# A change to a kernel

A Trainium2 kernel in raw Bass. Each change is traced through the code before it is run; then its result is given, and at the end why.

## The inputs

From the reference program:

~~~python
kernel_name = 'mk_adj_resnorm_d2_adj_256_4e2169'
~~~

The reference program's inputs, by name, type and shape:

~~~text
x: float32 [8, 2048, 256]
adj: int32 [8, 2048, 2048]
L0_gnn_W: float32 [512, 256]
L0_gnn_b: float32 [256]
L1_gnn_W: float32 [4, 256, 64]
L1_gnn_a_src: float32 [4, 5, 64]
L1_gnn_a_dst: float32 [4, 5, 64]
L1_gnn_bias: float32 [4, 64]
L1_gnn_ln_gamma: float32 [4, 64]
L1_gnn_ln_beta: float32 [4, 64]
~~~

## The kernel

This version passes the check below. Parts that the changes do not touch are left out, as marked.

~~~python
from contextlib import ExitStack
import concourse.bass as bass
from concourse import mybir
ALU = mybir.AluOpType
ACT = mybir.ActivationFunctionType
AX = mybir.AxisListType
F32 = mybir.dt.float32
F16 = mybir.dt.float16
BF16 = mybir.dt.bfloat16
I32 = mybir.dt.int32
U32 = mybir.dt.uint32
U8 = mybir.dt.uint8
P = 128
B, N, C = 8, 2048, 256
HEADS, HO = 4, 64
HW = HO + 1
S = 25
JT = N // P
TILES = B * JT
QT = 4
IB = QT * P
QUADS = TILES // QT
BQ = JT // QT
RING = 6
WORD = 16
WORDS = N // WORD
WPT = P // WORD
NIB = 4
TOP = 32
CH = 5
# ... lines 31 to 46 stand in the diff
        return here[0]
    def wait(self, sem, count):
        if count(self.last) <= 0:
            return
        assert count(self.first) > 0
        self.eng.wait_ge(sem, count(self.q))
def run_quads(eng, step):
# ... lines 54 to 67 stand in the diff
    return quad.q + (u + ahead) // QT, (u + ahead) % QT
class Chain:
    def __init__(self, eng, sem):
        self.eng, self.sem, self.n = eng, sem, 0
    def then(self, instruction):
        self.n += 1
        instruction.then_inc(self.sem, 1)
        self.eng.wait_ge(self.sem, self.n)
# ... lines 76 to 86 stand in the diff
            return ctx.enter_context(nc.sbuf_tensor(name, shape, dt))
        def ps(name, shape, dt):
            return ctx.enter_context(nc.psum_tensor(name, shape, dt))
        def sem(name):
            return ctx.enter_context(nc.semaphore(name))
        id16 = sb("id16", [P, P], F16)
        id32 = sb("id32", [P, P], F32)
        pack = sb("pack", [P, WPT], BF16)
        wordkey = sb("wordkey", [P, WORDS], F32)
# ... lines 96 to 102 stand in the diff
        wcat = sb("wcat", [P, 2, C + 2 * HEADS], F32)
        bias_b = sb("bias_b", [P, C], F32)
        gamma_b = sb("gamma_b", [P, C], F32)
        beta_b = sb("beta_b", [P, C], F32)
        eps0 = sb("eps0", [P, 1], F32)
        eps1 = sb("eps1", [P, 1], F32)
        rowbase = sb("rowbase", [P, TILES], F32)
        adj_sb = sb("adj_sb", [P, N], I32)
        mask_sb = sb("mask_sb", [P, N], F16)
        stage = sb("stage", [P, JT, P], BF16)
        maskT = sb("maskT", [P, RING * JT, IB], U8)
        key_a = sb("key_a", [P, WORDS], F32)
        key_b = sb("key_b", [P, WORDS], F32)
        top = sb("top", [P, TOP], F32)
        topi = sb("topi", [P, TOP], I32)
        part = sb("part", [P, TOP, NIB], I32)
        high = sb("high", [P, TOP], I32)
        value = sb("value", [P, TOP, NIB], F32)
        pad = sb("pad", [P, S], F32)
        lim = [sb(f"lim{p}", [P, 2], F32) for p in range(2)]
        idx = [sb(f"idx{p}", [P, S], U32) for p in range(2)]
        rows = sb("rows", [P, CH, CR * C], F32)
        cmax = sb("cmax", [P, CH, C], F32)
        agg = sb("agg", [P, C], F32)
        xt = [sb(f"xt{p}", [P, C], F32) for p in range(2)]
        xaT = sb("xaT", [P, 4, P], F32)
        r0 = sb("r0", [P, C], F32)
        st0 = sb("st0", [P, 6], F32)
# ... lines 131 to 169 stand in the diff
        s_x = [sem(f"s_xin{p}") for p in range(2)]
        s_mask = sem("s_mask")
# ... lines 172 to 175 left out
        s_keyread = sem("s_keyread")
        s_topk = sem("s_topk")
        s_idx = sem("s_idx")
        s_rows = [sem(f"s_rows{c}") for c in range(CH)]
        s_rfree = sem("s_rfree")
# ... lines 181 to 185 left out
        s_r0 = sem("s_r0")
        s_late = sem("s_late")
# ... lines 188 to 217 stand in the diff
                  (gamma_b[:], gamma.rearrange("h e -> (h e)").partition_broadcast(P)),
                  (beta_b[:], beta.rearrange("h e -> (h e)").partition_broadcast(P)),
                  (rowbase[:], c_base),
                  (dst[:, 0, :].rearrange("p (h e) -> p h e", h=HEADS), a_src[:, 0, :].partition_broadcast(P)),
                  (dst[:, 1, :].rearrange("p (h e) -> p h e", h=HEADS), a_dst[:, 0, :].partition_broadcast(P)),
                  (wcat[:, 0, 0:C].rearrange("p (h e) -> p h e", h=HEADS), w1.rearrange("h (c p) e -> p c h e", p=P)[:, 0]),
                  (wcat[:, 1, 0:C].rearrange("p (h e) -> p h e", h=HEADS), w1.rearrange("h (c p) e -> p c h e", p=P)[:, 1])]
# ... lines 225 to 227 left out
        def _(sp):
            for dst_ap, src in consts:
                sp.dma_start(dst_ap, src).then_inc(s_const, 16)
            sp.dma_start(adj_sb[:], adj_rows[0:P, :]).then_inc(s_adj, 16)
            def step(quad, u):
                s, p = QT * quad.q + u, u % 2
                if quad.on(u, -1):
                    quad.wait(s_mask, lambda q: QT * q + u + 1)
                    sp.dma_start(adj_sb[:], adj_rows[bass.ds((s + 1) * P, P), :]).then_inc(s_adj, 16)
                if quad.on(u, 0):
# ... lines 238 to 256 stand in the diff
                if not quad.on(u, 0):
                    return
                p = u % 2
                quad.wait(s_idx, lambda q: QT * q + u + 1)
                for c in range(CH):
                    quad.wait(s_rfree, lambda q: CH * (QT * q + u) + c + 1)
                    pool.sem_inc(s_go_pool, 1)
                    for r in range(CR):
                        k = c * CR + r
                        nc.gpsimd.indirect_dma_start(
                            rows[:, c, r * C:(r + 1) * C], None, x_rows,
                            bass.IndirectOffsetOnAxis(ap=idx[p][:, k:k + 1], axis=0)).then_inc(s_rows[c], 16)
            run_quads(pool, step)
        @block.scalar
        def _(act):
            act.wait_ge(s_const, CONST)
            act.wait_ge(s_setup, 1)
            def transposed(quad, u, g_of):
                qg, ug = after(quad, u, g_of)
                for hf in range(2):
                    quad.wait(s_T, lambda q: 2 * (QT * q + u + g_of) + hf + 1)
                    quad.wait(s_key, lambda q: QT * q + u + g_of)
                    src = pT[hf][:, :].rearrange("p (j i) -> p j i", i=P)
                    nc.scalar.activation(stage[:, hf * HALF:(hf + 1) * HALF, :], src, ACT.Copy).then_inc(s_stage, 1)
# ... lines 281 to 348 stand in the diff
            dve.wait_ge(s_const, CONST)
            for c in range(2):
                for k in range(2):
                    nc.vector.tensor_tensor(r0[:], wcat[:, c, 0:C], dst[:, k, :], ALU.mult).then_inc(s_wa, 1)
                    dve.wait_ge(s_wa, 4 * c + 2 * k + 1)
                    nc.vector.tensor_reduce(wcat[:, c, C + HEADS * k:C + HEADS * (k + 1)],
                                            r0[:].rearrange("p (h e) -> p h e", h=HEADS), axis=AX.X, op=ALU.add).then_inc(s_wa, 1)
                    dve.wait_ge(s_wa, 4 * c + 2 * k + 2)
            nc.vector.memset(r0[:, 0:1], 0.0).then_inc(s_blk, RING)
            nc.vector.memset(r0[:, 1:2], 0.0).then_inc(s_setup, 1)
            def top32(ch):
                a, b = key_a, key_b
                for k in range(0, TOP, 8):
                    ch.then(nc.vector.max(top[:, k:k + 8], a[:]))
# ... lines 363 to 392 stand in the diff
                                                bitmask[:].unsqueeze(1).to_broadcast([P, TOP, NIB]), ALU.bitwise_and))
                ch.then(nc.vector.tensor_tensor(value[:], high[:].unsqueeze(2).to_broadcast([P, TOP, NIB]),
                                                colkey[:].unsqueeze(1).to_broadcast([P, TOP, NIB]), ALU.add))
                ch.then(nc.vector.scalar_tensor_tensor(a3, part[:], 0.0, value[:], ALU.is_gt, ALU.mult))
                top32(ch)
                nc.vector.tensor_scalar(lim[p][:, 0:1], top[:, S:S + 1], 0.0, -BIG, ALU.is_gt, ALU.mult)
                nc.vector.tensor_scalar(lim[p][:, 1:2], top[:, 0:1], 0.0, BIG, ALU.is_gt, ALU.mult)
# ... lines 400 to 433 stand in the diff
                nc.vector.tensor_reduce(cmax[:, c, :], rows[:, c, :].rearrange("p (r f) -> p f r", f=C),
                                        axis=AX.X, op=ALU.max).then_inc(s_rfree, 1)
            def aggregate(quad, u):
                quad.wait(s_rfree, lambda q: CH * (QT * q + u + 2))
                quad.wait(s_xaT, lambda q: QT * q + u)
                ch = Chain(dve, s_maxc)
# ... lines 440 to 514 stand in the diff
            pe.wait_ge(s_const, CONST)
            pe.wait_ge(s_setup, 1)
            def transpose_mask(quad, u, g_of):
                quad.wait(s_mask, lambda q: QT * q + u + g_of + 1)
                for hf in range(2):
                    quad.wait(s_ring, lambda q: 2 * (QT * q + u + g_of - 1) + hf + 1)
                    for j in range(HALF):
                        jt = hf * HALF + j
                        last = nc.tensor.transpose(pT[hf][:, j * P:(j + 1) * P], mask_sb[:, jt * P:(jt + 1) * P], id16[:])
# ... lines 524 to 551 stand in the diff
                last.then_inc(s_xaT, 1)
                quad.wait(s_xaE, lambda q: QT * q + u)
                for c in range(4):
                    nc.tensor.matmul(p_lin, xaT[:, c, :], w0_sb[:, c, :], start=(c == 0), stop=False)
                nc.tensor.matmul(p_lin, ones_row[:], b0_sb[:], start=False, stop=True).then_inc(s_lin, 1)
            def product1(quad, u):
# ... lines 558 to 564 stand in the diff
                    nc.tensor.matmul(p_h, x1T[:, c, :], wcat[:, c, :], start=(c == 0), stop=(c == 1))
# ... lines 566 to 600 stand in the diff
    import numpy as np
# ... lines 602 to 610 stand in the diff
        "id32": (np.eye(P, dtype=np.float32), F32),
        "pack": (pack, BF16),
        "wordkey": (rows((WORDS - 1 - np.arange(WORDS)) * 2.0 ** WORD, np.float32), F32),
# ... lines 614 to 620 stand in the diff
        'L1_gnn_ln_gamma', 'L1_gnn_ln_beta']
_OUTS = [((B, N, C), 'float32')]
# ... lines 623 to 645 left out
~~~

## The check

Each version is built for the chip and then run in the instruction-level simulator with its race detector on. The run must end, and the outputs must be finite and agree with the reference within bounds. A version can fail by a data race, a semaphore race, a deadlock, NaN or inf, wrong values, a read of memory that it has not written, or a refusal by the build. The simulator fills memory that was never written with NaN and refuses most reads of bytes that still belong to an earlier tile.

## Change 1, to the kernel above

~~~diff
--- before.py
+++ after.py
@@ -31,16 +31,16 @@
 CR = S // CH
 HALF = JT // 2
 UNITS = JT * 2
+US = UNITS // QT
 UVB = 4
 BIG = 3.0e38
 FIN = QT * (BQ + 1)
-CHUNK_AFTER = [0, 2, 4, 5, 7]
 LN0_EPS = 1e-5
 HEAD_EPS = 1e-6
 LEAK = 0.01
 class Quad:
     def __init__(self, eng, q, first, last):
-        self.eng, self.q, self.first, self.last = eng, q, first, last
+        self.eng, self.q, self.first, self.last, self.par = eng, q, first, last, first // BQ % 2
     def on(self, u, lag):
         here = [0 <= QT * q + u - lag < TILES for q in (self.first, self.last)]
         assert here[0] == here[1]
@@ -54,14 +54,27 @@
     def quad(q, first, last):
         for u in range(QT):
             step(Quad(eng, q, first, last), u)
-    for a, b in ((0, 1), (1, BQ), (BQ, BQ + 1), (BQ + 1, BQ + 2), (BQ + 2, QUADS - 1), (QUADS - 1, QUADS),
-                 (QUADS, QUADS + 1), (QUADS + 1, QUADS + BQ), (QUADS + BQ, QUADS + BQ + 1),
-                 (QUADS + BQ + 1, QUADS + BQ + 2)):
-        if b == a + 1:
-            quad(a, a, a)
-        else:
-            with eng.Fori(a, b) as q:
-                quad(q, a, b - 1)
+    def loop(a, b):
+        with eng.Fori(a, b) as q:
+            quad(q, a, b - 1)
+    quad(0, 0, 0)
+    loop(1, BQ - 1)
+    quad(BQ - 1, BQ - 1, BQ - 1)
+    quad(BQ, BQ, BQ)
+    quad(BQ + 1, BQ + 1, BQ + 1)
+    loop(BQ + 2, 2 * BQ)
+    with eng.Fori(1, B // 2 - 1) as pair:
+        for par in range(2):
+            with eng.Fori(0, BQ) as k:
+                quad(pair * (2 * BQ) + (k + par * BQ), (2 + par) * BQ, (B - 4 + par + 1) * BQ - 1)
+    loop(QUADS - 2 * BQ, QUADS - BQ)
+    loop(QUADS - BQ, QUADS - 1)
+    quad(QUADS - 1, QUADS - 1, QUADS - 1)
+    quad(QUADS, QUADS, QUADS)
+    loop(QUADS + 1, QUADS + BQ - 1)
+    quad(QUADS + BQ - 1, QUADS + BQ - 1, QUADS + BQ - 1)
+    quad(QUADS + BQ, QUADS + BQ, QUADS + BQ)
+    quad(QUADS + BQ + 1, QUADS + BQ + 1, QUADS + BQ + 1)
 def projected(quad, u):
     return QT * quad.q + u - 1 if QT * quad.first + u <= TILES + 1 else TILES
 def after(quad, u, ahead):
@@ -76,11 +89,14 @@
     def end(self):
         self.eng.sem_clear(self.sem)
 def layers_program(nc, x, adj, w0, b0, w1, a_src, a_dst, bias1, gamma, beta,
-                   c_id16, c_id32, c_pack, c_wordkey, c_nib, c_mask, c_col, c_sel, c_base, out):
+                   c_id16, c_id32, c_pack, c_wordkey, c_nib, c_mask, c_col, c_base, out):
     x_rows = x.rearrange("b n c -> (b n) c")
     adj_rows = adj.rearrange("b n m -> (b n) m")
     out_rows = out.rearrange("b n c -> (b n) c")
-    x1_dram = nc.dram_tensor("x1_dram", (B * N, C), F32).ap()
+    xh_dram = nc.dram_tensor("xh_dram", (B * N, 2 * C), F32).ap()
+    r_dram = nc.dram_tensor("r_dram", (HEADS, B * N), F32).ap()
+    xh_blocks = xh_dram.rearrange("(m i p) c -> p (m i) c", i=QT, p=P)
+    out_blocks = out_rows.rearrange("(m i p) c -> p (m i) c", i=QT, p=P)
     ctx = ExitStack()
     with ctx:
         def sb(name, shape, dt):
@@ -96,7 +112,6 @@
         nibkey = sb("nibkey", [P, NIB], F32)
         bitmask = sb("bitmask", [P, NIB], I32)
         colkey = sb("colkey", [P, NIB], F32)
-        sel = sb("sel", [HEADS, HEADS, P], F32)
         w0_sb = sb("w0_sb", [P, 4, C], F32)
         b0_sb = sb("b0_sb", [1, C], F32)
         ones_row = sb("ones_row", [1, P], F32)
@@ -131,39 +146,37 @@
         mv0 = sb("mv0", [P, 2], F32)
         sd0 = sb("sd0", [P, 1], F32)
         rs0 = sb("rs0", [P, 1], F32)
-        x1 = [sb(f"x1_{p}", [P, C], F32) for p in range(2)]
+        xh = [sb(f"xh{p}", [P, 2, C], F32) for p in range(2)]
         x1T = sb("x1T", [P, 2, P], F32)
         hs = sb("hs", [P, 2 * JT, HEADS, HW], F32)
-        esT = sb("esT", [HEADS, RING * IB], F32)
-        bj = sb("bj", [P, 2 * JT, HEADS], F32)
-        dj = sb("dj", [P, 2 * JT, HEADS], F32)
-        ndj = sb("ndj", [P, 2 * JT, HEADS], F32)
-        rb = sb("rb", [P, HEADS, IB], F32)
+        qj = sb("qj", [P, 2 * JT, HEADS], F32)
+        dj = sb("dj", [P, HEADS], F32)
+        er = [sb(f"er{p}", [HEADS, P], F32) for p in range(2)]
+        rb = sb("rb", [P, 2, HEADS, IB], F32)
         uv = [sb(f"uv{k}", [P, 2, IB], F32) for k in range(UVB)]
+        sT = sb("sT", [HW, HEADS, IB], F32)
         rden = sb("rden", [P, QT, HEADS], F32)
         dst = sb("dst", [P, QT, C], F32)
-        x1r = [sb(f"x1r{p}", [P, C], F32) for p in range(2)]
-        oh = sb("oh", [P, C], F32)
-        sth = sb("sth", [P, HEADS, 6], F32)
-        mvh = sb("mvh", [P, HEADS, 2], F32)
-        sdh = sb("sdh", [P, HEADS], F32)
-        rsh = sb("rsh", [P, HEADS], F32)
-        stf = sb("stf", [P, 6], F32)
-        mvf = sb("mvf", [P, 2], F32)
+        xr = sb("xr", [P, QT, C], F32)
+        sth = sb("sth", [P, QT * HEADS, 6], F32)
+        mvh = sb("mvh", [P, QT * HEADS, 2], F32)
+        sdh = sb("sdh", [P, QT * HEADS], F32)
+        rsh = sb("rsh", [P, QT * HEADS], F32)
+        stf = sb("stf", [P, QT, 6], F32)
+        mvf = sb("mvf", [P, QT, 2], F32)
+        sdf = sb("sdf", [P, QT], F32)
+        rsf = sb("rsf", [P, QT], F32)
         r1 = sb("r1", [P, 1], F32)
-        sdf = sb("sdf", [P, 1], F32)
-        rsf = sb("rsf", [P, 1], F32)
-        outb = [sb(f"outb{p}", [P, C], F32) for p in range(2)]
         acc = [ps(f"acc{i}", [P, 512], F32) for i in range(QT)]
         pT = [ps(f"pT{i}", [P, HALF * P], F16) for i in range(2)]
         pA = ps("pA", [P, 512], F32)
         pB = ps("pB", [P, 512], F32)
         p_lin, p_key = pB[:, 0:C], pB[:, 384:384 + WORDS]
         p_h = pB[:, 0:C + 2 * HEADS]
+        p_ed = pB[:, C + HEADS:C + 2 * HEADS]
         p_x1T, p_es = pA[:, 0:2 * P], pA[0:HEADS, 2 * P:3 * P]
         s_const = sem("s_const")
         s_go_pool = sem("s_go_pool")
-        s_go_pe = sem("s_go_pe")
         s_setup = sem("s_setup")
         s_wa = sem("s_wa")
         s_adj = sem("s_adj")
@@ -188,30 +201,34 @@
         s_mv0 = sem("s_mv0")
         s_sd0 = sem("s_sd0")
         s_x1 = sem("s_x1")
-        s_x1st = [sem(f"s_x1store{p}") for p in range(2)]
+        s_xhst = [sem(f"s_xhst{p}") for p in range(2)]
+        s_rst = [sem(f"s_rst{p}") for p in range(2)]
         s_x1T = sem("s_x1T")
         s_x1E = sem("s_x1E")
         s_h = sem("s_h")
         s_proj = sem("s_proj")
         s_ed = sem("s_ed")
-        s_es = sem("s_es")
         s_rb = sem("s_rb")
         s_v = sem("s_v")
         s_u = sem("s_u")
         s_pe = sem("s_pe")
         s_blk = sem("s_blk")
+        s_sT = sem("s_sT")
+        s_back = sem("s_back")
         s_accfree = sem("s_accfree")
         s_norm = sem("s_norm")
-        s_x1r = [sem(f"s_x1load{p}") for p in range(2)]
+        s_hload = sem("s_hload")
+        s_hused = sem("s_hused")
+        s_x1load = sem("s_x1load")
         s_fin = sem("s_fin")
         s_mvh = sem("s_mvh")
         s_sdh = sem("s_sdh")
         s_mvf = sem("s_mvf")
         s_sdf = sem("s_sdf")
         s_out = sem("s_out")
-        s_st = [sem(f"s_st{p}") for p in range(2)]
+        s_st = sem("s_st")
         consts = [(id16[:], c_id16), (id32[:], c_id32), (pack[:], c_pack), (wordkey[:], c_wordkey),
-                  (nibkey[:], c_nib), (bitmask[:], c_mask), (colkey[:], c_col), (sel[:], c_sel),
+                  (nibkey[:], c_nib), (bitmask[:], c_mask), (colkey[:], c_col),
                   (w0_sb[:], w0.rearrange("(c p) o -> p c o", p=P)),
                   (b0_sb[:], b0.rearrange("(a n) -> a n", a=1)),
                   (bias_b[:], bias1.rearrange("h e -> (h e)").partition_broadcast(P)),
@@ -238,19 +255,34 @@
                     quad.wait(s_r0, lambda q: QT * q + u - 1)
                     sp.dma_start(xt[p][:], x_rows[bass.ds(s * P, P), :]).then_inc(s_x[p], 16)
                 if quad.on(u, 2):
-                    quad.wait(s_x1, lambda q: QT * q + u - 1)
-                    sp.dma_start(x1_dram[bass.ds((s - 2) * P, P), :], x1[p][:]).then_inc(s_x1st[p], 16)
-                if quad.on(u, FIN):
-                    quad.wait(s_out, lambda q: QT * q + u - FIN - 1)
-                    quad.wait(s_x1st[p], lambda q: 16 * (2 * q + (u - FIN) // 2 + 1))
-                    sp.dma_start(x1r[p][:], x1_dram[bass.ds((s - FIN) * P, P), :]).then_inc(s_x1r[p], 16)
-                if quad.on(u, FIN + 1):
-                    quad.wait(s_out, lambda q: QT * q + u - FIN)
-                    sp.dma_start(out_rows[bass.ds((s - FIN - 1) * P, P), :], outb[1 - p][:]).then_inc(s_st[1 - p], 16)
+                    quad.wait(s_proj, lambda q: QT * q + u - 1)
+                    sp.dma_start(xh_dram[bass.ds((s - 2) * P, P), :], xh[p][:].rearrange("p a c -> p (a c)")).then_inc(s_xhst[p], 16)
+                    sp.dma_start(r_dram[:, bass.ds((s - 2) * P, P)], er[p][:]).then_inc(s_rst[p], 16)
+                if u == QT - 1 and quad.on(u, QT * BQ - QT):
+                    m = quad.q - BQ + 1
+                    for o in range(2):
+                        quad.wait(s_rst[o], lambda q: 32 * (q - BQ + 2))
+                    quad.wait(s_v, lambda q: UNITS * (q - BQ))
+                    dst_rb = rb[:, bass.ds(m % 2, 1), :, :].rearrange("p a h i -> p (a h) i")
+                    src_rb = r_dram[:, bass.ds(m * IB, IB)].partition_broadcast(P)
+                    sp.dma_start(dst_rb, src_rb).then_inc(s_rb, 16)
+                fin = quad.on(u, FIN)
+                if u == 0 and quad.on(u, FIN + QT):
+                    quad.wait(s_out, lambda q: q - BQ - 1)
+                    sp.dma_start(out_blocks[:, bass.ds((quad.q - BQ - 2) * QT, QT), :], xr[:]).then_inc(s_st, 16)
+                if fin and u == 0:
+                    quad.wait(s_st, lambda q: 16 * (q - BQ - 1))
+                    for o in range(2):
+                        quad.wait(s_xhst[o], lambda q: 32 * (q - BQ))
+                    sp.dma_start(xr[:], xh_blocks[:, bass.ds((quad.q - BQ - 1) * QT, QT), C:2 * C]).then_inc(s_hload, 16)
+                if fin and u == 2:
+                    quad.wait(s_hused, lambda q: q - BQ)
+                    sp.dma_start(xr[:], xh_blocks[:, bass.ds((quad.q - BQ - 1) * QT, QT), 0:C]).then_inc(s_x1load, 16)
             run_quads(sp, step)
+            sp.wait_ge(s_st, 16 * QUADS)
             for p in range(2):
-                sp.wait_ge(s_st[p], 16 * TILES // 2)
-                sp.wait_ge(s_x1st[p], 16 * TILES // 2)
+                sp.wait_ge(s_xhst[p], 16 * TILES // 2)
+                sp.wait_ge(s_rst[p], 16 * TILES // 2)
         @block.gpsimd
         def _(pool):
             def step(quad, u):
@@ -281,68 +313,74 @@
                     quad.wait(s_blk, lambda q: q + (u + g_of) // QT + 1)
                     nc.scalar.activation(maskT[:, bass.ds(qg % RING * JT + hf * HALF, HALF), ug * P:(ug + 1) * P],
                                          src, ACT.Copy).then_inc(s_ring, 1)
-            def relu_units(quad, u, part):
-                par = (quad.q - BQ) // BQ % 2 * JT
-                for n in range(part * 4, part * 4 + 4):
-                    jt, hh, k = QT * u + n // 2, n % 2, n % UVB
-                    quad.wait(s_pe, lambda q: UNITS * (q - BQ) + 8 * u + n - UVB + 1)
-                    for i in range(2):
-                        h = 2 * hh + i
-                        last = nc.scalar.activation(uv[k][:, i, :], rb[:, h, :], ACT.Relu,
-                                                    bias=ndj[:, bass.ds(par + jt, 1), h], scale=bj[:, bass.ds(par + jt, 1), h])
-                    last.then_inc(s_v, 1)
+            def scaled(quad, u, n):
+                jt, hh, k = QT * u + n // 2, n % 2, n % UVB
+                quad.wait(s_pe, lambda q: UNITS * (q - BQ) + US * u + n - UVB + 1)
+                for i in range(2):
+                    h = 2 * hh + i
+                    last = nc.scalar.activation(uv[k][:, i, :], rb[:, bass.ds(quad.q % 2, 1), h, :].rearrange("p a i -> p (a i)"),
+                                                ACT.Copy, scale=qj[:, (1 - quad.par) * JT + jt, h:h + 1])
+                last.then_inc(s_v, 1)
+            def scaled_units(quad, u, a, b):
+                if quad.on(u, QT * BQ):
+                    for n in range(a, b):
+                        scaled(quad, u, n)
             def step(quad, u):
-                s, p = QT * quad.q + u, u % 2
-                if quad.on(u, -1):
-                    transposed(quad, u, 1)
-                att = quad.on(u, QT * BQ)
-                if att and u == 0:
-                    for h in range(HEADS):
-                        quad.wait(s_es, lambda q: HEADS * (q - BQ) + h + 1)
-                        nc.scalar.activation(rb[:, h, :], pA[:, :], ACT.Exp, scale=1.0 - LEAK).then_inc(s_rb, 1)
-                    act.wait_ge(s_rb, HEADS * (quad.q - BQ + 1))
+                if quad.on(u, QT * BQ):
+                    act.wait_ge(s_proj, projected(quad, u))
+                    if u == 0:
+                        quad.wait(s_rb, lambda q: 16 * (q - BQ + 1))
                 if quad.on(u, 1):
                     quad.wait(s_xaT, lambda q: QT * q + u)
                     quad.wait(s_lin, lambda q: QT * q + u - 1)
                     nc.scalar.activation(xaT[:, :, :], pA[:, :].rearrange("p (c i) -> p c i", c=4), ACT.Copy).then_inc(s_xaE, 1)
-                if att:
-                    act.wait_ge(s_proj, projected(quad, u))
-                    relu_units(quad, u, 0)
+                if u == 0 and quad.on(u, FIN):
+                    quad.wait(s_pe, lambda q: UNITS * (q - BQ))
+                    quad.wait(s_back, lambda q: q - BQ - 1)
+                    for h in range(HEADS):
+                        last = nc.scalar.activation(sT[:, h, :], acc[h][0:HW, :], ACT.Copy)
+                    last.then_inc(s_sT, 1)
+                scaled_units(quad, u, 0, 1)
+                if quad.on(u, -1):
+                    transposed(quad, u, 1)
+                scaled_units(quad, u, 1, 3)
                 if quad.on(u, 1):
                     quad.wait(s_mv0, lambda q: QT * q + u)
                     nc.scalar.activation(sd0[:], mv0[:, 1:2], ACT.Sqrt, bias=eps0[:]).then_inc(s_sd0, 1)
-                if att:
-                    relu_units(quad, u, 1)
+                if u == 2 and quad.on(u, FIN):
+                    quad.wait(s_mvh, lambda q: q - BQ)
+                    nc.scalar.activation(sdh[:], mvh[:, :, 1], ACT.Sqrt, bias=eps1[:]).then_inc(s_sdh, 1)
+                scaled_units(quad, u, 3, 5)
                 if quad.on(u, 1):
                     project(quad, u)
-                if quad.on(u, FIN):
-                    quad.wait(s_mvh, lambda q: QT * q + u - FIN + 1)
-                    nc.scalar.activation(sdh[:, :], mvh[:, :, 1], ACT.Sqrt, bias=eps1[:]).then_inc(s_sdh, 1)
-                    quad.wait(s_mvf, lambda q: QT * q + u - FIN + 1)
-                    nc.scalar.activation(sdf[:], mvf[:, 1:2], ACT.Sqrt, bias=eps0[:]).then_inc(s_sdf, 1)
+                scaled_units(quad, u, 5, 8)
+                if u == 3 and quad.on(u, FIN):
+                    quad.wait(s_mvf, lambda q: q - BQ)
+                    nc.scalar.activation(sdf[:], mvf[:, :, 1], ACT.Sqrt, bias=eps0[:]).then_inc(s_sdf, 1)
             def project(quad, u):
+                p = (u - 1) % 2
                 qg, ug = after(quad, u, -1)
                 quad.wait(s_x1T, lambda q: QT * q + u)
                 nc.scalar.activation(x1T[:, :, :], p_x1T.rearrange("p (c i) -> p c i", c=2), ACT.Copy).then_inc(s_x1E, 1)
                 quad.wait(s_h, lambda q: QT * q + u)
                 quad.wait(s_pe, lambda q: UNITS * (q + (u - 1) // QT - BQ))
+                quad.wait(s_rst[p], lambda q: 16 * (2 * q + (u - 1) // 2))
                 t = qg // BQ % 2 * JT + qg % BQ * QT + ug
-                hcopy = nc.scalar.activation(hs[:, bass.ds(t, 1), :, 0:HO],
-                                             pB[:, 0:C].rearrange("p (t h e) -> p t h e", t=1, h=HEADS), ACT.Copy)
-                hcopy.then_inc(s_ed, 1)
-                nc.scalar.activation(esT[:, bass.ds(qg % RING * IB + ug * P, P)], p_es, ACT.Copy).then_inc(s_ed, 1)
-                ed = pB[:, C + HEADS:C + 2 * HEADS]
-                nc.scalar.activation(bj[:, bass.ds(t, 1), :], ed.unsqueeze(1), ACT.Exp).then_inc(s_ed, 1)
-                nc.scalar.activation(dj[:, bass.ds(t, 1), :], ed.unsqueeze(1), ACT.Exp, scale=LEAK).then_inc(s_ed, 1)
-                quad.wait(s_ed, lambda q: 4 * (QT * q + u))
-                nc.scalar.activation(ndj[:, bass.ds(t, 1), :], dj[:, bass.ds(t, 1), :], ACT.Copy, scale=-1.0).then_inc(s_proj, 1)
+                nc.scalar.activation(dj[:], p_ed, ACT.Exp, scale=LEAK).then_inc(s_ed, 1)
+                nc.scalar.activation(qj[:, bass.ds(t, 1), :], p_ed.unsqueeze(1), ACT.Exp, scale=1.0 - LEAK)
+                nc.scalar.activation(er[p][:], p_es, ACT.Exp, scale=1.0 - LEAK)
+                nc.scalar.activation(xh[p][:, 1, :], pB[:, 0:C], ACT.Copy)
+                quad.wait(s_ed, lambda q: QT * q + u)
+                nc.scalar.activation(hs[:, bass.ds(t, 1), :, HO], dj[:].unsqueeze(1), ACT.Copy)
+                for h in range(HEADS):
+                    last = nc.scalar.activation(hs[:, bass.ds(t, 1), h, 0:HO], pB[:, h * HO:(h + 1) * HO].unsqueeze(1), ACT.Copy,
+                                                scale=dj[:, h:h + 1])
+                last.then_inc(s_proj, 1)
             quad0 = Quad(act, 0, 0, 0)
             transposed(quad0, 0, 0)
             run_quads(act, step)
         @block.vector
         def _(dve):
-            for t in range(2 * JT):
-                nc.vector.memset(hs[:, t, :, HO:HW], 1.0)
             nc.vector.memset(ones_row[:], 1.0)
             nc.vector.memset(eps0[:], LN0_EPS)
             nc.vector.memset(eps1[:], HEAD_EPS).then_inc(s_rfree, CH)
@@ -363,30 +401,32 @@
                     if k + 8 < TOP:
                         ch.then(nc.vector.match_replace(b[:], top[:, k:k + 8], a[:], 0.0))
                         a, b = b, a
-            def early(quad, u, g_of):
-                p = (u + g_of) % 2
-                g = QT * quad.q + u + g_of
+            def mask(quad, u, g_of):
                 quad.wait(s_adj, lambda q: 16 * (QT * q + u + g_of + 1))
                 quad.wait(s_T, lambda q: 2 * (QT * q + u + g_of))
                 nc.vector.tensor_scalar(mask_sb[:], adj_sb[:], 0.0, None, ALU.not_equal).then_inc(s_mask, 1)
+            a3, b3 = (k[:].rearrange("p (t n) -> p t n", n=NIB) for k in (key_a, key_b))
+            def search_words(quad, u, g_of, ch):
                 quad.wait(s_key, lambda q: QT * q + u + g_of + 1)
-                ch = Chain(dve, s_topk)
                 ch.then(nc.vector.scalar_tensor_tensor(key_b[:], p_key, 0.0, wordkey[:], ALU.is_gt, ALU.mult))
                 ch.then(nc.vector.tensor_tensor(key_a[:], p_key, key_b[:], ALU.add))
                 nc.vector.memset(pad[:, 0:1], 0.0).then_inc(s_keyread, 1)
                 top32(ch)
+            def search_nibbles(ch):
                 ch.then(nc.vector.tensor_copy(topi[:], top[:]))
                 nc.vector.tensor_scalar(high[:], topi[:], 10, (WORDS - 1) << 6, ALU.logical_shift_right, ALU.bitwise_and)
                 for n in range(NIB):
                     last = nc.vector.tensor_scalar(part[:, :, n], topi[:], WORD - NIB * (n + 1), 15,
                                                    ALU.logical_shift_right, ALU.bitwise_and)
                 ch.then(last)
-                a3, b3 = (k[:].rearrange("p (t n) -> p t n", n=NIB) for k in (key_a, key_b))
                 ch.then(nc.vector.tensor_tensor(value[:], high[:].unsqueeze(2).to_broadcast([P, TOP, NIB]),
                                                 nibkey[:].unsqueeze(1).to_broadcast([P, TOP, NIB]), ALU.add))
                 ch.then(nc.vector.scalar_tensor_tensor(b3, part[:], 0.0, value[:], ALU.is_gt, ALU.mult))
                 ch.then(nc.vector.tensor_tensor(a3, part[:], b3, ALU.add))
                 top32(ch)
+            def search_columns(quad, u, g_of, ch):
+                p = (u + g_of) % 2
+                g = QT * quad.q + u + g_of
                 ch.then(nc.vector.tensor_copy(topi[:], top[:]))
                 nc.vector.tensor_scalar(high[:], topi[:], 2, N - NIB, ALU.logical_shift_right, ALU.bitwise_and)
                 ch.then(nc.vector.tensor_tensor(part[:], topi[:].unsqueeze(2).to_broadcast([P, TOP, NIB]),
@@ -400,34 +440,30 @@
                 ch.then(nc.vector.tensor_scalar(pad[:], top[:, 0:S], 0.0, top[:, 0:1], ALU.is_equal, ALU.mult))
                 ch.then(nc.vector.tensor_tensor(pad[:], pad[:], top[:, 0:S], ALU.add))
                 ch.then(nc.vector.tensor_scalar(pad[:], pad[:], 1.0, -1.0, ALU.max, ALU.mult))
-                ch.then(nc.vector.tensor_scalar(idx[p][:], pad[:], rowbase[:, bass.ds(g, 1)], None, ALU.add))
-                nc.vector.memset(pad[:, 0:1], 0.0).then_inc(s_idx, 1)
+                nc.vector.tensor_scalar(idx[p][:], pad[:], rowbase[:, bass.ds(g, 1)], None, ALU.add).then_inc(s_idx, 1)
                 ch.end()
-            def late(quad, u):
+            def residual(quad, u, ch):
                 p = (u - 1) % 2
                 quad.wait(s_lin, lambda q: QT * q + u)
                 nc.vector.scalar_tensor_tensor(r0[:], p_lin, 0.0, xt[p][:], ALU.max, ALU.add).then_inc(s_r0, 1)
                 quad.wait(s_r0, lambda q: QT * q + u)
-                ch = Chain(dve, s_late)
                 ch.then(nc.vector.bn_stats(st0[:], r0[:]))
                 ch.then(nc.vector.bn_aggr(mv0[:], st0[:]))
                 nc.vector.memset(r1[:], 0.0).then_inc(s_mv0, 1)
+            def norm0(quad, u, ch):
+                p = (u - 1) % 2
                 quad.wait(s_sd0, lambda q: QT * q + u)
                 ch.then(nc.vector.reciprocal(rs0[:], sd0[:]))
                 ch.end()
-                quad.wait(s_x1st[p], lambda q: 16 * (2 * q + (u - 1) // 2))
+                quad.wait(s_xhst[p], lambda q: 16 * (2 * q + (u - 1) // 2))
                 quad.wait(s_x1T, lambda q: QT * q + u - 2)
-                nc.vector.tensor_scalar(x1[p][:], r0[:], mv0[:, 0:1], rs0[:], ALU.subtract, ALU.mult).then_inc(s_x1, 1)
+                nc.vector.tensor_scalar(xh[p][:, 0, :], r0[:], mv0[:, 0:1], rs0[:], ALU.subtract, ALU.mult).then_inc(s_x1, 1)
             def masked(quad, u, n):
-                par = (quad.q - BQ) // BQ % 2 * JT
-                jt, hh, k = QT * u + n // 2, n % 2, n % UVB
-                quad.wait(s_v, lambda q: UNITS * (q - BQ) + 8 * u + n + 1)
-                m = maskT[:, bass.ds((quad.q - BQ) % RING * JT + jt, 1), :].rearrange("p a i -> p (a i)")
-                for i in range(2):
-                    last = nc.vector.scalar_tensor_tensor(uv[k][:, i, :], uv[k][:, i, :],
-                                                          dj[:, bass.ds(par + jt, 1), 2 * hh + i], m, ALU.add, ALU.mult)
-                last.then_inc(s_u, 1)
-                if u == QT - 1 and n == 7:
+                jt, k = QT * u + n // 2, n % UVB
+                quad.wait(s_v, lambda q: UNITS * (q - BQ) + US * u + n + 1)
+                m = maskT[:, bass.ds((quad.q - BQ) % RING * JT + jt, 1), :].to_broadcast([P, 2, IB])
+                nc.vector.scalar_tensor_tensor(uv[k][:], uv[k][:], 1.0, m, ALU.max, ALU.mult).then_inc(s_u, 1)
+                if u == QT - 1 and n == US - 1:
                     nc.vector.memset(r1[:], 0.0).then_inc(s_blk, 1)
             def maximum(quad, u, c):
                 quad.wait(s_rows[c], lambda q: 16 * CR * (QT * q + u + 1))
@@ -440,75 +476,115 @@
                 ch.then(nc.vector.tensor_reduce(agg[:], cmax[:].rearrange("p c f -> p f c"), axis=AX.X, op=ALU.max))
                 nc.vector.tensor_scalar(agg[:], agg[:], lim[u % 2][:, 0:1], lim[u % 2][:, 1:2], ALU.max, ALU.min).then_inc(s_agg, 1)
                 ch.end()
-            def norm(quad):
-                quad.wait(s_pe, lambda q: UNITS * (q - BQ))
+            def divide(quad):
+                quad.wait(s_back, lambda q: q - BQ)
+                quad.wait(s_out, lambda q: q - BQ - 1)
                 ch = Chain(dve, s_norm)
+                sums = [a[:, 0:HEADS * HW].rearrange("p (h e) -> p h e", h=HEADS) for a in acc]
                 for i in range(QT):
-                    sums = acc[i][:, 0:HEADS * HW].rearrange("p (h e) -> p h e", h=HEADS)
-                    last = nc.vector.reciprocal(rden[:, i, :], sums[:, :, HO])
+                    last = nc.vector.reciprocal(rden[:, i, :], sums[i][:, :, HO])
                 ch.then(last)
                 for i in range(QT):
-                    sums = acc[i][:, 0:HEADS * HW].rearrange("p (h e) -> p h e", h=HEADS)
-                    last = nc.vector.tensor_tensor(dst[:, i, :].rearrange("p (h e) -> p h e", h=HEADS), sums[:, :, 0:HO],
+                    last = nc.vector.tensor_tensor(dst[:, i, :].rearrange("p (h e) -> p h e", h=HEADS), sums[i][:, :, 0:HO],
                                                    rden[:, i, :].unsqueeze(2).to_broadcast([P, HEADS, HO]), ALU.mult)
                 ch.then(last)
                 ch.end()
                 nc.vector.memset(r1[:], 0.0).then_inc(s_accfree, 1)
+            heads = dst[:].rearrange("p i (h e) -> p (i h) e", h=HEADS)
+            def per_head(a):
+                return a.unsqueeze(2).to_broadcast([P, QT * HEADS, HO])
+            def per_column(a):
+                return a[:].unsqueeze(1).to_broadcast([P, QT, C])
             def finish(quad, u):
-                p = u % 2
-                m = quad.q - BQ - 1
-                t = m // BQ % 2 * JT + m % BQ * QT + u
                 ch = Chain(dve, s_fin)
-                quad.wait(s_out, lambda q: QT * q + u - FIN)
-                oh3 = oh[:].rearrange("p (h e) -> p h e", h=HEADS)
-                def per_head(a):
-                    return a.unsqueeze(2).to_broadcast([P, HEADS, HO])
-                ch.then(nc.vector.tensor_tensor(oh[:], dst[:, u, :], bias_b[:], ALU.add))
-                ch.then(nc.vector.scalar_tensor_tensor(oh3, oh3, 0.0, hs[:, bass.ds(t, 1), :, 0:HO].rearrange("p a h e -> p (a h) e"),
-                                                       ALU.max, ALU.add))
-                for h in range(HEADS):
-                    last = nc.vector.bn_stats(sth[:, h, :], oh3[:, h, :])
-                ch.then(last)
-                for h in range(HEADS):
-                    last = nc.vector.bn_aggr(mvh[:, h, :], sth[:, h, :])
-                ch.then(last)
-                nc.vector.memset(r1[:], 0.0).then_inc(s_mvh, 1)
-                ch.then(nc.vector.tensor_tensor(oh3, oh3, per_head(mvh[:, :, 0]), ALU.subtract))
-                quad.wait(s_sdh, lambda q: QT * q + u - FIN + 1)
-                ch.then(nc.vector.reciprocal(rsh[:], sdh[:]))
-                ch.then(nc.vector.tensor_tensor(oh3, oh3, per_head(rsh[:]), ALU.mult))
-                ch.then(nc.vector.tensor_tensor(oh[:], oh[:], gamma_b[:], ALU.mult))
-                ch.then(nc.vector.tensor_tensor(oh[:], oh[:], beta_b[:], ALU.add))
-                quad.wait(s_x1r[p], lambda q: 16 * (2 * q + (u - FIN) // 2 + 1))
-                ch.then(nc.vector.tensor_tensor(oh[:], oh[:], x1r[p][:], ALU.add))
-                ch.then(nc.vector.bn_stats(stf[:], oh[:]))
-                ch.then(nc.vector.bn_aggr(mvf[:], stf[:]))
-                nc.vector.memset(r1[:], 0.0).then_inc(s_mvf, 1)
-                quad.wait(s_sdf, lambda q: QT * q + u - FIN + 1)
+                if u == 1:
+                    ch.then(nc.vector.tensor_tensor(dst[:], dst[:], per_column(bias_b), ALU.add))
+                    quad.wait(s_hload, lambda q: 16 * (q - BQ))
+                    ch.then(nc.vector.scalar_tensor_tensor(dst[:], dst[:], 0.0, xr[:], ALU.max, ALU.add))
+                    nc.vector.memset(r1[:], 0.0).then_inc(s_hused, 1)
+                    for h in range(QT * HEADS):
+                        last = nc.vector.bn_stats(sth[:, h, :], heads[:, h, :])
+                    ch.then(last)
+                    for h in range(QT * HEADS):
+                        last = nc.vector.bn_aggr(mvh[:, h, :], sth[:, h, :])
+                    ch.then(last)
+                    nc.vector.memset(r1[:], 0.0).then_inc(s_mvh, 1)
+                if u == 2:
+                    ch.then(nc.vector.tensor_tensor(heads, heads, per_head(mvh[:, :, 0]), ALU.subtract))
+                    quad.wait(s_sdh, lambda q: q - BQ)
+                    ch.then(nc.vector.reciprocal(rsh[:], sdh[:]))
+                    ch.then(nc.vector.tensor_tensor(heads, heads, per_head(rsh[:]), ALU.mult))
+                    ch.then(nc.vector.tensor_tensor(dst[:], dst[:], per_column(gamma_b), ALU.mult))
+                    ch.then(nc.vector.tensor_tensor(dst[:], dst[:], per_column(beta_b), ALU.add))
+                if u == 3:
+                    quad.wait(s_x1load, lambda q: 16 * (q - BQ))
+                    ch.then(nc.vector.tensor_tensor(dst[:], dst[:], xr[:], ALU.add))
+                    for i in range(QT):
+                        last = nc.vector.bn_stats(stf[:, i, :], dst[:, i, :])
+                    ch.then(last)
+                    for i in range(QT):
+                        last = nc.vector.bn_aggr(mvf[:, i, :], stf[:, i, :])
+                    ch.then(last)
+                    nc.vector.memset(r1[:], 0.0).then_inc(s_mvf, 1)
+                if u > 0:
+                    ch.end()
+            def finish_rows(quad):
+                ch = Chain(dve, s_fin)
+                quad.wait(s_sdf, lambda q: q - BQ)
                 ch.then(nc.vector.reciprocal(rsf[:], sdf[:]))
-                quad.wait(s_st[p], lambda q: 16 * (2 * q + (u - FIN) // 2))
-                nc.vector.tensor_scalar(outb[p][:], oh[:], mvf[:, 0:1], rsf[:], ALU.subtract, ALU.mult).then_inc(s_out, 1)
+                for i in range(QT):
+                    last = nc.vector.tensor_scalar(xr[:, i, :], dst[:, i, :], mvf[:, i, 0:1], rsf[:, i:i + 1], ALU.subtract, ALU.mult)
+                last.then_inc(s_out, 1)
                 ch.end()
             def step(quad, u):
-                if u == 0 and quad.on(u, FIN):
-                    norm(quad)
-                if quad.on(u, -1):
-                    early(quad, u, 1)
-                if quad.on(u, 1):
-                    late(quad, u)
-                att, gather = quad.on(u, QT * BQ), quad.on(u, 0)
-                if att:
-                    dve.wait_ge(s_proj, projected(quad, u))
-                for n in range(8):
+                ahead, behind, att, gather, fin = (quad.on(u, lag) for lag in (-1, 1, QT * BQ, 0, FIN))
+                search, later = Chain(dve, s_topk), Chain(dve, s_late)
+                def units(*ns):
                     if att:
-                        masked(quad, u, n)
-                    if gather and n in CHUNK_AFTER:
-                        maximum(quad, u, CHUNK_AFTER.index(n))
+                        for n in ns:
+                            masked(quad, u, n)
+                def maxima(*cs):
+                    if gather:
+                        for c in cs:
+                            maximum(quad, u, c)
+                if ahead:
+                    mask(quad, u, 1)
+                units(0)
+                if fin and u == 0:
+                    divide(quad)
+                if behind:
+                    residual(quad, u, later)
+                units(1)
+                if ahead:
+                    search_words(quad, u, 1, search)
+                if behind:
+                    norm0(quad, u, later)
+                units(2)
+                if ahead:
+                    search_nibbles(search)
+                maxima(0)
+                units(3)
+                if ahead:
+                    search_columns(quad, u, 1, search)
+                maxima(1)
+                units(4)
+                if fin:
+                    finish(quad, u)
+                maxima(2)
+                units(5)
+                maxima(3)
+                units(6)
+                maxima(4)
                 if gather:
                     aggregate(quad, u)
-                if quad.on(u, FIN):
-                    finish(quad, u)
-            early(Quad(dve, 0, 0, 0), 0, 0)
+                if fin and u == QT - 1:
+                    finish_rows(quad)
+                units(7)
+            first, search = Quad(dve, 0, 0, 0), Chain(dve, s_topk)
+            mask(first, 0, 0)
+            search_words(first, 0, 0, search)
+            search_nibbles(search)
+            search_columns(first, 0, 0, search)
             run_quads(dve, step)
         @block.tensor
         def _(pe):
@@ -524,28 +600,22 @@
                     last.then_inc(s_T, 1)
                 quad.wait(s_stage, lambda q: 2 * (QT * q + u + g_of + 1))
                 quad.wait(s_keyread, lambda q: QT * q + u + g_of)
-                quad.wait(s_proj, lambda q: QT * q + u + g_of - 2)
+                quad.wait(s_r0, lambda q: QT * q + u + g_of - 1)
                 for jt in range(JT):
                     last = nc.tensor.matmul(p_key[:, jt * WPT:(jt + 1) * WPT], stage[:, jt, :], pack[:], start=True, stop=True)
                 last.then_inc(s_key, 1)
-            def spread(quad):
-                for h in range(HEADS):
-                    if h == 0:
-                        pe.wait_ge(s_proj, projected(quad, 0))
-                    else:
-                        quad.wait(s_rb, lambda q: HEADS * (q - BQ) + h)
-                    pe.sem_inc(s_go_pe, 1)
-                    nc.tensor.matmul(pA[:, :], sel[:, h, :], esT[:, bass.ds((quad.q - BQ) % RING * IB, IB)],
-                                     start=True, stop=True).then_inc(s_es, 1)
+            def back(quad):
+                quad.wait(s_sT, lambda q: q - BQ)
+                for i in range(QT):
+                    for h in range(HEADS):
+                        last = nc.tensor.transpose(acc[i][:, h * HW:(h + 1) * HW], sT[:, h, i * P:(i + 1) * P], id32[0:HW, 0:HW])
+                last.then_inc(s_back, 1)
             def product0(quad, u):
                 p = (u - 1) % 2
                 quad.wait(s_agg, lambda q: QT * q + u)
                 quad.wait(s_x[p], lambda q: 16 * (2 * q + (u - 1) // 2 + 1))
                 quad.wait(s_proj, lambda q: QT * q + u - 1)
-                if u == 0 and quad.on(u, QT * BQ):
-                    quad.wait(s_rb, lambda q: HEADS * (q - BQ + 1))
-                if quad.on(u, -1):
-                    quad.wait(s_keyread, lambda q: QT * q + u + 2)
+                quad.wait(s_keyread, lambda q: QT * q + u + 1)
                 for c in range(4):
                     src = (xt[p] if c < 2 else agg)[:, c % 2 * P:(c % 2 + 1) * P]
                     last = nc.tensor.transpose(pA[:, c * P:(c + 1) * P], src, id32[:])
@@ -558,7 +628,7 @@
                 p = (u - 1) % 2
                 quad.wait(s_x1, lambda q: QT * q + u)
                 for c in range(2):
-                    last = nc.tensor.transpose(p_x1T[:, c * P:(c + 1) * P], x1[p][:, c * P:(c + 1) * P], id32[:])
+                    last = nc.tensor.transpose(p_x1T[:, c * P:(c + 1) * P], xh[p][:, 0, c * P:(c + 1) * P], id32[:])
                 last.then_inc(s_x1T, 1)
                 quad.wait(s_x1E, lambda q: QT * q + u)
                 for c in range(2):
@@ -566,35 +636,32 @@
                 for c in range(2):
                     last = nc.tensor.matmul(p_es, wcat[:, c, C:C + HEADS], x1T[:, c, :], start=(c == 0), stop=(c == 1))
                 last.then_inc(s_h, 1)
-            def attend(quad, u, part):
-                par = (quad.q - BQ) // BQ % 2 * JT
-                for n in range(4 * part, 4 * part + 4):
+            def attend(quad, u, a, b):
+                if not quad.on(u, QT * BQ):
+                    return
+                for n in range(a, b):
                     jt, hh, k = QT * u + n // 2, n % 2, n % UVB
-                    quad.wait(s_u, lambda q: UNITS * (q - BQ) + 8 * u + n + 1)
+                    quad.wait(s_u, lambda q: UNITS * (q - BQ) + US * u + n + 1)
                     for i in range(2):
                         h = 2 * hh + i
-                        for it in range(QT):
-                            last = nc.tensor.matmul(acc[it][:, h * HW:(h + 1) * HW], uv[k][:, i, it * P:(it + 1) * P],
-                                                    hs[:, bass.ds(par + jt, 1), h, :].rearrange("p a e -> p (a e)"),
-                                                    start=(jt == 0 and h == 0), stop=(jt == JT - 1 and h == HEADS - 1),
-                                                    skip_group_check=True)
+                        last = nc.tensor.matmul(acc[h][0:HW, :], hs[:, (1 - quad.par) * JT + jt, h, :], uv[k][:, i, :],
+                                                start=(jt == 0), stop=(jt == JT - 1))
                     last.then_inc(s_pe, 1)
             def step(quad, u):
-                att = quad.on(u, QT * BQ)
+                if quad.on(u, 1):
+                    product0(quad, u)
                 if quad.on(u, -1):
                     transpose_mask(quad, u, 1)
-                if att and u == 0:
-                    spread(quad)
-                if quad.on(u, 1):
-                    product0(quad, u)
-                if att:
+                if u == 0 and quad.on(u, FIN):
+                    back(quad)
+                if quad.on(u, QT * BQ):
                     if u == 0:
                         quad.wait(s_accfree, lambda q: q - BQ)
                     pe.wait_ge(s_proj, projected(quad, u))
-                    attend(quad, u, 0)
-                    attend(quad, u, 1)
+                attend(quad, u, 0, 3)
                 if quad.on(u, 1):
                     product1(quad, u)
+                attend(quad, u, 3, 8)
             transpose_mask(Quad(pe, 0, 0, 0), 0, 0)
             run_quads(pe, step)
 def constants():
@@ -602,9 +669,6 @@
     j = np.arange(P)
     pack = np.zeros((P, WPT), np.float32)
     pack[j, j // WORD] = 2.0 ** (WORD - 1 - j % WORD)
-    sel = np.zeros((HEADS, HEADS, P), np.float32)
-    for h in range(HEADS):
-        sel[h, h, :] = 1.0
     rows = lambda v, dt: np.tile(np.asarray(v, dt)[None, :], (P, 1))
     return {
         "id16": (np.eye(P, dtype=np.float16), F16),
@@ -614,7 +678,6 @@
         "nibkey": (rows(16.0 * (NIB - 1 - np.arange(NIB)), np.float32), F32),
         "bitmask": (rows(2 ** (NIB - 1 - np.arange(NIB)), np.int32), I32),
         "colkey": (rows(4.0 - np.arange(NIB), np.float32), F32),
-        "sel": (sel, F32),
         "rowbase": (rows((np.arange(TILES) // JT + 1) * float(N), np.float32), F32),
     }
 _INS = ['x', 'adj', 'L0_gnn_W', 'L0_gnn_b', 'L1_gnn_W', 'L1_gnn_a_src', 'L1_gnn_a_dst', 'L1_gnn_bias',
~~~

### Trace

1. Hunks in order.
 - Constants: `US = UNITS // QT` = 32/4 = 8; `CHUNK_AFTER` goes; `Quad` gains `par`.
 - `run_quads`: new loop splits, with a nested pair loop.
 - DRAM: `x1_dram` becomes `xh_dram` (x1 and h side by side) and `r_dram`.
 - SBUF: `sel`, `esT`, `bj`, `ndj`, `x1r`, `oh`, `outb` go; `xh`, `qj`, `er`, `sT`, `xr` and a double `rb` come.
 - Semaphores: `s_xhst`, `s_rst`, `s_sT`, `s_back`, `s_hload`, `s_hused`, `s_x1load`, one `s_st`.
 - SP: stores xh and er, loads `rb` by broadcast, loads xr twice, stores out per quad.
 - ACT: `scaled` replaces `relu_units`; `sT` copy; new `project`.
 - DVE: search split in three, `masked` as one max-mult over two heads, `divide`, `finish` per quad.
 - PE: `spread` goes, `back` comes, `attend` writes `acc[h][0:HW, :]`.

2. Algebra. Old weight: mask·(relu(rb·bj − dj) + dj) = mask·max(r·b, d), with b = exp(ed), d = exp(LEAK·ed). New: max(r·qj, 1)·mask with qj = exp((1−LEAK)·ed), and hs scaled by dj, column HO set to dj. d·max(r·q, 1) = max(r·b, d). It agrees. The removed memset of column HO to 1.0 is replaced by the write of `dj` in `project` for each t before use.

3. Loop cover. BQ = 16/4 = 4, QUADS = 32, B = 8. Quads: 0; 1..2; 3; 4; 5; 6..7; pairs 1..2 with par 0 and 1, giving 8..23; loop(24, 28); loop(28, 31); 31; 32; 33..34; 35; 36; 37. All of 0..37 once. Pair bounds: first = (2+par)·4 = 8 or 12, last = (4+par+1)·4−1 = 19 or 23. True for pair 1 and 2. `par` = first // 4 % 2: quads 4..7 → 1, 8..11 → 0, 12..15 → 1. `loop(6,8)` first 6 → 1; 24 → 0; 28 → 1; 32 → 0. Constant over each loop.

4. Does `on` change within a loop? For lag FIN = 20, u=0, q=5: 0, on; 6 on. For FIN + QT = 24, q=6: 0, on; q=5: off. For lag −1, q=31 u=3: 128, off; quad 31 is alone. For lag QT·BQ−QT = 12: q=3 u=3 gives 3 on; q=34 u=3: 127 on; q=35: off; quad 35 is alone. For lag 1 and 2: q=32 u=0 gives 127 and 126; u=1, lag 2: 127. Quad 32 alone. Lag 16: q=4..35. Lag 20: q=5..36. Lag 24: q=6..37. Assertions on `on` hold.

5. `wait` asserts count(first) > 0 if count(last) > 0. s_st 16·(q−5): q=5 gives 0, skipped; loop 6..7 positive. `quad.wait(s_v, 32·(q−4))` in the rb load: q=4 → 0 skipped, 5 alone. `s_pe 32·(q + (u−1)//4 − 4)` in `project`: u=0 gives q−5, u>0 gives q−4; q=5 alone, 6 first positive. `s_pe` in `scaled` at q=4, n<4, u=0: ≤0 at quad alone. `s_xhst` 16·(2q + (u−1)//2): q=1,u=0: 2−1 = 1, positive. `s_rst` the same. `s_x1T` QT·q+u−2: fine. `s_out` q−BQ−1 in the store: q=6 gives 1; in `divide` q=5 gives 0, q=6 gives 1.

6. Does the attention of the quad use the right parity? At quad q, attended block m = q−4 belongs to batch m//4, and its hs half is (m//4 % 2)·JT = (1 − par)·JT. The write half in `project` is qg//4 % 2 with qg the present tile's quad. At q=4, u=0, `project` writes tile 15, half 0, the last of batch 0, after the unit 0..4 of u=0. Units at u=0 use jt 0..3, hs of batch 0 tiles 0..3. Tile 15 is used at u=3. `projected(quad, u)` = 4q+u−1: at q=4, u=0: 15, tiles 0..14. At u=1, 16. Enough.

7. hs overwrite: tile 16 (q=4,u=1) writes half 1. Tile 32 at q=8,u=1 writes half 0, attended by quads 4..7; wait s_pe ≥ 32·(8−4) = 128, all four quads done. Tile 31 at q=8,u=0 waits 96: half 1, next used by 8..11; previous use none. Tile 47 at q=12,u=0 writes half 0 and waits s_pe ≥ 32·7; fine. `qj` is read by ACT itself, after its wait on `s_proj`, and overwritten after the same s_pe wait.

8. rb broadcast load: src is `r_dram[:, IB]` `[HEADS, IB]` broadcast to [P, HEADS, IB]; dst [P, HEADS, IB]. For m=0 at q=3,u=3, s=15: tiles of m are 0..3. Wait s_rst[o] ≥ 32·(3−4+2) = 32 → two tiles per parity, tiles 0..3. Can tile 4, 5 fill it? An SP wait on ≥ 32 with later DMAs outstanding: by then SP has issued stores up to s−2 = 13 on s_rst, so 14 stores, 7 per parity. The count 32 can be met by partial increments from several stores in flight together. The skill page on DMA warns of precisely this for two DMAs sharing one semaphore. Question: are two stores on one parity in flight together?

9. `er[p]` overwrite waits `s_rst[p] ≥ 16·(2q + (u−1)//2)` in `project` of that tile: tile t=4q+u−1 needs all earlier stores of that parity, t//2 of them. t=4, q=1,u=1: 16·2 = 32. Right. The store of t waits `s_proj` ≥ t+1: quad.wait(s_proj, 4q+u−1) with s−2 = t, so t+1. So one store per parity is in flight. The partial fill closes. The same holds for s_xhst: `norm0` waits for `xh[p]` store count before x1 and thus before project.

10. xr load at q=5,u=0: wait s_xhst[o] ≥ 32·(q−4) = 32, tiles 0..3 of block 0. Good. Column C:2C holds h, unscaled copy of pB; matches the old residual hs without dj. `xh_blocks` "(m i p) c -> p (m i) c": slice [(q−5)·4, 4], shape [P, 4, C]. Fine. s_hload: one DMA per quad, s_x1load one per quad; waited by `finish`. xr reuse: x1 load waits s_hused after DVE read; h load waits s_st 16·(q−5) at q=6: 16, store of block 0 issued just before at u==0. Good. `finish_rows` overwrites xr at u=3 after the chain waits on its xr read. Fine.

11. `s_fin` chain with `end`: u=1,2,3 then `finish_rows`. `finish(quad,0)` creates no instruction, no clear. Each Chain starts with the semaphore at 0. `s_late`: `residual` and `norm0` share `later`; end clears after reciprocal. `s_topk`: `search` continues across functions; n persists in the object. Interleaved s_fin or s_maxc use other semaphores. In `search_columns`, the final `idx` write now signals s_idx without a chain; `ch.end()` clears after previous waits met. The idx write follows the pad chain. pad is rewritten next at `search_words` by memset, after idx write on the same engine; that is write after read, and the chain's waits in `search_words` ahead of the memset cover it.

12. lim writes: two unchained `tensor_scalar`, later chained ops follow; unchanged. `mask` of the next tile waits s_T for mask_sb. Fine. `divide`: after s_back.

13. PSUM acc. `attend` writes acc[h][0:65, 512], start at jt == 0 for each h, each own bank. `scaled` ... ACT copies sT from acc[h][0:HW] at q=5,u=0 after s_pe ≥ 32. PE `back` transposes sT [65, 128] into acc[i][:, h·65..] [128, 65], identity id32[0:65, 0:65]; waits s_sT, so ACT finished reading. Four transposes per bank, nothing accumulating. Then `attend` at q=5 waits s_accfree ≥ 1, after `divide`. The first value: quad 4 s_accfree count 0.

14. Deadlock across engines at q=5,u=0. ACT: waits s_proj ≥ 20, s_rb, xaT copy waits s_xaT ≥ 20; PE product0 first, needing s_agg from DVE of q=4,u=3, s_keyread ≥ 21. Keyread 21 is tile 20, done by DVE at q=4,u=3. ACT s_proj ≥ 4q+u−1 = 19 at u=0: ACT's own earlier work. `sT` copy needs s_pe 32, where PE finishes attends 3..7 of q=4,u=3. That needs DVE unit 7 of u=3, the last thing in the step. Then ACT `scaled` 0. DVE u=0: mask(s_T), then masked 0 waits s_v 1 from ACT `scaled` 0, after sT. PE: product0, transpose_mask(u+1).

15. transpose_mask on PE waits s_mask (DVE first), s_ring from ACT (previous), then s_stage: ACT `transposed`, which is after `scaled` 0. `scaled` 0 waits s_pe for n−4, already done. Then `transposed` waits s_T, fine, s_blk: 6 at q=5, u=0, met by the setup increment of `RING`. Then p_key matmul waits s_r0 ≥ 4q+u: DVE `residual` needing units(0) then `divide` at u=0, which needs s_back. PE `back` comes after transpose_mask! At q=5,u=0: PE transpose_mask(u=0,g_of=1) waits `quad.wait(s_r0, 4q+u+1−1)` = 20. DVE: `units(0)`, `divide` (waits s_back ≥ 1), then `residual`, which increments s_r0 to which value?

16. `residual` at step (q,u) waits s_lin ≥ 4q+u and then s_r0 ≥ 4q+u, so it raises s_r0 to 4q+u = 20. PE's transpose_mask at q=5,u=0 needs s_r0 ≥ 4·5+0+1−1 = 20. So PE waits for `residual` of the same step, which sits behind `divide`, which needs `s_back` from `back`, placed after transpose_mask on PE. Is s_r0 offset by an initial increment? The printed increments: `residual` only, once per step from s=1; SP waits s_r0 ≥ 4q+u−1 for xt. At s=1 it becomes 1, and the self-wait `s_r0 ≥ QT * q + u` = 1 agrees. Any extra initial increment would make that self-wait useless. The first `.then_inc` for setup lines shown give s_rfree, s_wa, s_blk, s_setup, not s_r0.

17. Recheck `quad.wait(s_back, lambda q: q - BQ)` in `divide` at q=5: 1. `back` increments once per call, first at q=5, u=0 (`quad.on(0, FIN)`: 20−20 = 0). In PE `step` the order is product0, transpose_mask, back. transpose_mask is called when on(0, −1): s+1 = 21 < 128, yes. Its wait for s_r0: `quad.wait(s_r0, lambda q: QT * q + u + g_of - 1)`, g_of = 1: 4·5 + 0 = 20. DVE: `fin and u == 0: divide(quad)` precedes `if behind: residual`. So PE waits s_r0 = 20, DVE waits s_back = 1. A cycle with no outside supply: s_r0 has reached 19 from q=4,u=3, and s_back is 0.

18. Could the wait be met otherwise? s_back has only the increment in `back`; s_r0 has only `residual`. Before this, at u=0 of q=4 no `divide` exists, so the steps up to 19 run: residual(s) needs s_lin from product0, which precedes transpose_mask on PE. The engine streams are in program order, so neither can pass the other.

19. Forecast: the algebra, loop split, semaphore counts and buffer reuse close. The one fault met is the cycle at quad 5, u = 0: PE in transpose_mask at `s_r0 ≥ 20`, DVE in `divide` at `s_back ≥ 1`. It holds on every schedule, so the run should stop without ending.

Verdict before the run: it deadlocks (chance of passing: 6 in 100).

### Result

The version deadlocked.

~~~text
DeadlockException: Deadlock detected!
simulate(): machine quiescent with 54 timeline(s) still parked — deadlock:
  core 0 I-12332: parked on SemWait { wait: SyncWait { sync_type: semaphore, id: 146, ant_name: Some("s_back"), wait_mode: sem_ge_imm, wait_value: Some(1), wait_reg: None }, receive_overhead_ns: 7 }
  core 0 I-19753: parked on SemWait { wait: SyncWait { sync_type: semaphore, id: 126, ant_name: Some("s_r0"), wait_mode: sem_ge_imm, wait_value: Some(20), wait_reg: None }, receive_overhead_ns: 29 }
[cut]
~~~

## Trying a fix

Steps 15 to 17 found it. The `s_r0` wait for 20 is PE's in `transpose_mask` at quad 5, u = 0; the `s_back` wait for 1 is DVE's in `divide`. PE must issue `back` before that wait; its own needs, `s_sT` and the earlier `product0`, do not depend on the mask transpose.

~~~diff
--- before.py
+++ after.py
@@ -651,8 +651,8 @@
                 if quad.on(u, 1):
                     product0(quad, u)
+                if u == 0 and quad.on(u, FIN):
+                    back(quad)
                 if quad.on(u, -1):
                     transpose_mask(quad, u, 1)
-                if u == 0 and quad.on(u, FIN):
-                    back(quad)
                 if quad.on(u, QT * BQ):
                     if u == 0:
~~~

ACT copies `sT` after `s_xaT` and the earlier quad's `s_pe`, both raised before `back`, and before it reaches `transposed`. So `s_sT`, `s_back`, `divide`, `residual` and `s_r0` follow in turn. No count or buffer changes, and `attend` still waits for `s_accfree`. The risk is a later fault that the stop at quad 5 hid, in `finish`, the `xr` loads or the pair loop; their printed waits close when recounted. Chance of passing: 84 in 100.

The patched version deadlocked.

~~~text
DeadlockException: Deadlock detected!
simulate(): machine quiescent with 41 timeline(s) still parked — deadlock:
  core 0 I-1248: parked on SemWait { wait: SyncWait { sync_type: semaphore, id: 138, ant_name: Some("s_proj"), wait_mode: sem_ge_imm, wait_value: Some(128), wait_reg: None }, receive_overhead_ns: 0 }
  core 0 I-17832: parked on SemWait { wait: SyncWait { sync_type: semaphore, id: 141, ant_name: Some("s_v"), wait_mode: sem_ge_imm, wait_value: Some(897), wait_reg: None }, receive_overhead_ns: 7 }
  core 0 I-17834: parked on DeviceAcquire { device: Engine { engine: DVE, component: WAIT_STAGE }, role: OTHER, parts: DeviceParts { mask: 65535, mode: 0 } }
  core 0 I-22851: parked on DeviceAcquire { device: Engine { engine: PE, component: WAIT_STAGE }, role: OTHER, parts: DeviceParts { mask: 65535, mode: 0 } }
[cut]
~~~

### A second try, on top of the first

The first fault is gone: quad 5 is passed, and a fault that it hid now shows at quad 32. `s_v` 897 = 32·28 + 1 is DVE's wait in `masked` at q = 32, u = 0, n = 0; `s_proj` 128 is SP's store wait at u = 1. Both wait for ACT, whose `xaT` copy needs `s_xaT` ≥ 128 from PE. PE's `product0` still runs there, for tile 127, and the change made its `s_keyread` wait unconditional: 4·32 + 0 + 1 = 129. `search_words` raises it once per tile, so it ends at 128. The old wait stood under `quad.on(u, -1)`. A repair can wait only where tile 4q + u exists, which is `quad.on(u, 0)`. The other printed waits past the last tile stay within their counts.

~~~diff
--- before.py
+++ after.py
@@ -616,5 +616,6 @@
                 quad.wait(s_x[p], lambda q: 16 * (2 * q + (u - 1) // 2 + 1))
                 quad.wait(s_proj, lambda q: QT * q + u - 1)
-                quad.wait(s_keyread, lambda q: QT * q + u + 1)
+                if quad.on(u, 0):
+                    quad.wait(s_keyread, lambda q: QT * q + u + 1)
                 for c in range(4):
                     src = (xt[p] if c < 2 else agg)[:, c % 2 * P:(c % 2 + 1) * P]
~~~

At step 128 no wait is emitted; PE already waited for 128 at step 127, so tile 127's key is read before `p_lin` is written again. Quads 31 and 32 stand outside the loops, so `on` is constant wherever it is asked. The tail counts recount: `s_rst` reaches 1024 per parity, `s_out` 32, `s_back` 32. Left is a race or a value that shows only when a run ends, which neither deadlocked run could exclude. Chance of passing: 85 in 100.

The patched version passed the check.

The first patch took the run past quad 5; the second, on top of it, let it end and pass. The guard was not run alone, and the patched version was not run on a chip. Both faults are cured and the change is kept. At u = 0, where `quad.on(u, FIN)` holds, PE now waits for `s_sT` before the mask transpose. The printed lines of the second deadlock do not name `s_keyread`; that cause follows from the code, and the run that passed, which differs only in the guard, bears it out. By the code, `residual` before `divide` would break the first cycle too.

## Why change 1 failed

The deciding rule rests on the code and the Trainium skill's architecture page: each engine runs its own stream and meets others only through semaphores, so a cycle of waits has no exit. Before the change, `norm` read the accumulators with no trip back through PE, so DVE's place for it waited for nothing that PE issues later in the step. A chip would hang as well, since the cycle is in the program.

The second rule: a wait for at least a count must not ask for more increments than the program makes. The old `product0` kept within it by asking only where `quad.on(u, -1)` holds. In the new order it runs before `transpose_mask` and asks for the present tile's increment, so it may ask wherever the present tile exists, and no further.

The trace in hindsight. The verdict was right. Step 15 found the cycle and steps 16 to 18 settled it. Step 14 is false in "waits s_proj ≥ 20": `projected` gives 4·5 + 0 − 1 = 19, as that step says later. Step 14's "waits s_v 1" is a slip too: at `q` = 5 `masked` asks for 32·1 + 0 + 0 + 1 = 33. Step 19 is false in saying that the semaphore counts close, as the run of the first try showed: step 14 checked the `s_keyread` wait of `product0` at `q` = 5 and not past the last tile. The first result settles the doubt in step 16 about an offset on `s_r0`: its wait for 20 stayed parked.

To carry over. When a change adds a handshake between two engines inside a software-pipelined step, list each engine's waits and increments in program order at the first step where the new stage is active, and recount unguarded waits in the last steps against the total increments.
